# A change to a kernel

A Trainium2 kernel in raw Bass. Each change is traced through the code before it is run; then its result is given, and at the end why.

## The inputs

From the reference program:

~~~python
kernel_name = 'mk_xattn_seq_d1_seqx_r4_8f152c'
~~~

The reference program's inputs, by name, type and shape:

~~~text
x: float32 [8, 512, 256]
ctx_1024: float32 [8, 512, 256]
L0_xattn_scorer_logits: float32 [1, 512]
L0_xattn_ln1_g: float32 [256]
L0_xattn_ln1_b: float32 [256]
L0_xattn_c_attn_w: float32 [256, 768]
L0_xattn_c_attn_b: float32 [768]
L0_xattn_attn_proj_w: float32 [256, 256]
L0_xattn_attn_proj_b: float32 [256]
L0_xattn_lnx_g: float32 [256]
L0_xattn_lnx_b: float32 [256]
L0_xattn_q_attn_w: float32 [256, 256]
L0_xattn_q_attn_b: float32 [256]
L0_xattn_x_kv_w: float32 [256, 512]
L0_xattn_x_kv_b: float32 [512]
L0_xattn_x_proj_w: float32 [256, 256]
L0_xattn_x_proj_b: float32 [256]
L0_xattn_ln2_g: float32 [256]
L0_xattn_ln2_b: float32 [256]
L0_xattn_fc_w: float32 [256, 1024]
L0_xattn_fc_b: float32 [1024]
L0_xattn_mlp_proj_w: float32 [1024, 256]
L0_xattn_mlp_proj_b: float32 [256]
~~~

## The kernel

This version passes the check below. Parts that the changes do not touch are left out, as marked.

~~~python
from contextlib import ExitStack
import numpy as np
import concourse.bass as bass
from concourse import mybir
F32 = mybir.dt.float32
BF16 = mybir.dt.bfloat16
ACT = mybir.ActivationFunctionType
ALU = mybir.AluOpType
AX = mybir.AxisListType
P = 128
NB, T, H = 8, 512, 256
NH = 16
HD = H // NH
INNER = 4 * H
EPS = 1e-5
SCALE = HD ** -0.5
TB = T // P
HC = H // P
FC = INNER // P
GH = 4
NG = NH // GH
HP = NH // HC
VW = HD + 1
VROW = NH * VW + (32 - VW)
NEG = -3.0e38
STACK = 6 * HD
LAST = {"self": 0, "cross": 2}
KMAX = {"self": STACK, "cross": STACK + 3}
KALL = {kind: KMAX[kind] + 2 for kind in KMAX}
PARTS = {"q": (0, 1, 0, 1, 2, 0), "k": (0, 0, 1, 1, 0, 2)}
PAIRS = FC // 2
GELU_CUBIC = 0.044715
TP = 2
COLS = {}
for _name, _n in (("ln1_g", HC), ("ln1_b", HC), ("lnx_g", HC), ("lnx_b", HC), ("ln2_g", HC),
                  ("ln2_b", HC), ("q1", HC), ("k1", HC), ("q2", HC), ("k2", HC), ("fc_b", FC)):
    COLS[_name] = (sum(n for _, n in COLS.values()), _n)
NCOL = sum(n for _, n in COLS.values())
ROWS = ("v1", "proj1", "v2", "proj2", "mlp")
TILES = 3
GT = GH * TILES
BEATS = NG * GT
LEAD = GT + 6
PV_AT, ON_AT, MT_AFTER = {4: (0, 1), 7: (2, 3)}, 10, 2
BEAT = ("M", "S", "PV", "MT", "ON", "plan")
MAX_BANKS, EXP_BANKS = 3, 2
PLAN = {
# ... lines 48 to 55 left out
UNUSUAL = {
# ... lines 57 to 77 left out
EMPTY = (("Y", 0), ("X", NB))
OFFSET = {"L1": 1, "t1": 1, "q1": 1, "k1": 1, "v1": 1, "dq1": 1, "dk1": 1,
# ... lines 80 to 82 left out
FIRST, END = -1, NB + 2
# ... lines 84 to 96 left out
def other(name):
    return name[0] + ("2" if name[1] == "1" else "1")
class Attn:
    def __init__(self, kind, like, i):
        off = 0 if kind == "self" else -1
        self.kind, self.like, self.b = kind, like + off, i + off
        if kind == "self":
            self.n = 0 if self.like == 0 else 2 * self.b - 1
        else:
            self.n = 2 * NB - 1 if self.like == NB - 1 else 2 * self.b + 2
def attention_of(slot, like, i):
    if slot == "X":
        return Attn("self", like, i) if 0 <= like < NB else None
    return Attn("cross", like, i) if 1 <= like <= NB else None
def beside(slot, like, i, way):
    step = way if slot == ("X" if way < 0 else "Y") else 0
    there = ("Y" if slot == "X" else "X", like + step, i + step)
    return beside(*there, way) if there[:2] in EMPTY else there
# ... lines 115 to 117 left out
        def fixed(name, position, part=None):
            at, tile = around[1 + position // BEATS], position % BEATS
            if at is not None:
                yield name, tile if part is None else part, at.like, at.b, at, tile // GT
# ... lines 122 to 136 left out
def is_dense(name):
    return name not in ("M", "S", "PV", "R1", "R2", "R3", "L1", "u", "G", "y", "ma", "dR", "dq1", "dk1", "dq2", "dk2")
# ... lines 139 to 146 left out
    def __init__(self, like):
        self.like, self.within = like, {}
    def after(self, name, part):
        for key in (name, f"{name}.{part}"):
            self.within[key] = self.within.get(key, 0) + 1
    def __call__(self, name):
        return STARTED[self.like].get(name, 0) + self.within.get(name, 0)
def ordered(like, i):
    seen = Seen(like)
    for item in items(like, i):
        yield item, seen
        seen.after(item[0], item[1])
MAX_TILES = ((3,), (2,), (1, 0))
EXP_TILES = ((0,), (1,), (2, 3))
def widths(kind):
    return [min(T, P * (q + 1) + LAST[kind]) for q in range(TB)]
def block_kernel(nc, x, ctx, logits, w_qkv, w_proj1, w_q2, w_kv2, w_proj2, w_fc, w_mlp, cols, rows, out):
    with ExitStack() as stack:
        def sb(name, shape, dt=F32):
            return stack.enter_context(nc.sbuf_tensor(name, shape, dt))
        def sem(name):
            return stack.enter_context(nc.semaphore(name))
        max_scores = stack.enter_context(nc.psum_tensor("max_scores", [P, MAX_BANKS, T], F32))
        scores = stack.enter_context(nc.psum_tensor("scores", [P, EXP_BANKS, T], F32))
        pv_out = stack.enter_context(nc.psum_tensor("pv_out", [P, T], F32))
        dense = stack.enter_context(nc.psum_tensor("dense", [P, 2, T], F32))
        qkv_w = sb("qkv_w", [P, HC, 3 * H])
        proj1_w = sb("proj1_w", [P, HC, H])
        q2_w = sb("q2_w", [P, HC, H])
        kv2_w = sb("kv2_w", [P, HC, 2 * H])
        proj2_w = sb("proj2_w", [P, HC, H])
        fc_w = sb("fc_w", [P, HC, INNER])
        mlp_w = sb("mlp_w", [P, FC, H])
        col = sb("col", [P, NCOL])
        row = sb("row", [P, len(ROWS), H])
        ident = sb("ident", [P, P])
        ident_b = sb("ident_b", [P, P], BF16)
        mask = {"self": sb("mask_self", [P, P], BF16), "cross": sb("mask_cross", [P, P + 2], BF16)}
        minus_half = sb("minus_half", [P, TB])
        x_in = sb("x_in", [P, TB, H])
        hidden1 = sb("hidden1", [P, TB, H])
        hold = sb("hold", [P, TB, H])
        hidden2 = sb("hidden2", [P, TB, H])
        normed = sb("normed", [P, TB, H])
        attn_out = sb("attn_out", [P, TB, H])
        feat_a = sb("feat_a", [P, HC, T])
        feat_b = sb("feat_b", [P, HC, T])
        inner = sb("inner", [P, FC, T])
        key_bias = inner[0:1, 0, :]
        key_rest = inner[0:1, 1:3, :]
        key_parts = inner[0:1, 3:5, :].bitcast(BF16).rearrange("p a (b t) -> p (a b) t", t=T)
        signs_both = inner[0:3, 5, :].bitcast(BF16)
        signs = {"minus": signs_both[:, 0:T], "plus": signs_both[:, T:2 * T]}
        parts = {s: sb(f"parts_{s}", [P, 3, HC, T], BF16) for s in "qk"}
        rest = {s: sb(f"rest_{s}", [P, HC, T]) for s in "qk"}
        gelu_temp = [normed[:].rearrange("p t h -> p (t h)").rearrange("p (c t) -> p c t", t=T), rest["q"][:], rest["k"][:]]
        gelu_temp.append(gelu_temp[0])
        q_stack = [[sb(f"q_stack_{k}{h}", [KALL["cross"], NH // 2, T], BF16) for h in range(2)] for k in range(2)]
        k_stack = [[sb(f"k_stack_{k}{h}", [KALL["cross"], NH // 2, T], BF16) for h in range(2)] for k in range(2)]
        v_ones = [sb(f"v_ones_{k}", [P, TB, VROW]) for k in range(2)]
        row_max = sb("row_max", [P, 2, GH * TB])
        max_parts = sb("max_parts", [P, P], BF16)
        max_rows = sb("max_rows", [2 * GH * TB, P], BF16)
        WMAX = sum(widths("cross"))
        probs = sb("probs", [P, 2 * GH, WMAX])
# ... lines 212 to 218 left out
        shift = sb("shift", [P, TB])
        qkv_loaded = sem("qkv_loaded")
        weights_loaded = sem("weights_loaded")
        params_loaded = sem("params_loaded")
        consts_pool = sem("consts_pool")
        consts_dve = sem("consts_dve")
        const_rows_loaded = sem("const_rows_loaded")
        cross_rows_loaded = sem("cross_rows_loaded")
        x_loaded = sem("x_loaded")
        ctx_loaded = sem("ctx_loaded")
        resid_loaded = sem("resid_loaded")
        out_stored = sem("out_stored")
        stack_loaded = {n: [sem(f"{n}_stacked_{half}") for half in range(2)] for n in ("q1", "k1", "q2", "k2")}
# ... lines 232 to 246 left out
        hi = {n: sem(f"{n}_hi") for n in stack_loaded}
# ... lines 248 to 264 left out
        block = stack.enter_context(nc.Block())
        def wait(eng, sem_, value):
            if not (isinstance(value, int) and value <= 0):
                eng.wait_ge(sem_, value)
        def gate(eng, sem_, value):
            eng.wait_ge(sem_, value)
            eng.sem_inc(gates_passed, 1)
        def iterations(eng, body, after_first=None):
            for like in range(FIRST, END):
                body(like, like)
                if like == FIRST and after_first:
                    after_first()
# ... lines 277 to 287 left out
                return v_ready[name], b * 2 + part + 1
            if name in sum_ready:
                return sum_ready[name], b * 2 + part + 1
            if name == "f":
                return square_ready, b * FC + part + 1
            return out_ready, b * TB + part + 1
        def mask_of(kind, q):
            return mask[kind][:, 0:widths(kind)[q] - P * q]
        def prob_cols(kind):
            at, found = 0, []
            for k in range(TB):
                w = widths(kind)[TB - 1 - k]
                found.append((at, T - w, w))
                at += w
            return found
        @block.sync
        def _(sp):
            sp.dma_start(x_in[:], x[0].rearrange("(t p) h -> p t h", p=P)).then_inc(x_loaded, 16)
            sp.dma_start(col[:], cols).then_inc(params_loaded, 16)
            sp.dma_start(qkv_w[:], w_qkv.rearrange("(c p) n -> p c n", p=P)).then_inc(qkv_loaded, 16)
            sp.dma_start(row[:], rows.partition_broadcast(P)).then_inc(params_loaded, 16)
            sp.dma_start(key_bias[:], logits).then_inc(params_loaded, 16)
            for dst, src in ((proj1_w, w_proj1), (kv2_w, w_kv2), (q2_w, w_q2), (proj2_w, w_proj2),
                             (fc_w, w_fc), (mlp_w, w_mlp)):
                sp.dma_start(dst[:], src.rearrange("(c p) n -> p c n", p=P)).then_inc(weights_loaded, 16)
            sp.wait_ge(consts_pool, POOL_CONSTS)
            for turn_ in range(2):
                for half in range(2):
                    sp.dma_start(k_stack[turn_][half][KMAX["self"]:KALL["self"], :, :],
                                 signs["minus"][0:2, :].unsqueeze(1).to_broadcast([2, NH // 2, T])
                                 ).then_inc(const_rows_loaded, 16)
            def rows_for_cross(n):
                if n == 2:
                    sp.wait_ge(consts_dve, DVE_CONSTS)
                for half in range(2):
                    queries, keys = q_stack[n % 2][half], k_stack[n % 2][half]
                    if n == 2:
                        for dst, src in ((keys[KMAX["cross"]:KALL["cross"], :, :], signs["minus"][0:2, :]),
                                         (queries[STACK:KMAX["cross"], :, :], signs["plus"][:])):
                            sp.dma_start(dst, src.unsqueeze(1).to_broadcast([src.shape[0], NH // 2, T])
                                         ).then_inc(cross_rows_loaded, 16)
                        for r in range(3):
                            sp.dma_start(keys[STACK + r:STACK + r + 1, :, :],
                                         key_parts[0:1, r:r + 1, :].to_broadcast([1, NH // 2, T])).then_inc(cross_rows_loaded, 16)
                    elif n == 2 * NB - 1:
                        sp.dma_start(keys[STACK:KALL["cross"], :, :], k_stack[0][half][STACK:KALL["cross"], :, :]
                                     ).then_inc(cross_rows_loaded, 16)
                        sp.dma_start(queries[STACK:KMAX["cross"], :, :], q_stack[0][half][STACK:KMAX["cross"], :, :]
                                     ).then_inc(cross_rows_loaded, 16)
            def body(like, i):
                for (name, part, blike, b, at, g), seen in ordered(like, i):
                    if name == "dR":
                        wait(sp, resid_ready["R2"], seen("R2"))
                        sp.dma_start(hidden1[:], x[b].rearrange("(t p) h -> p t h", p=P)).then_inc(resid_loaded, 16)
                    if name == "tc" and part == HC - 1 and blike < NB - 1:
                        wait(sp, turned["tc"], (b + 1) * HC)
                        if blike + 2 < NB:
                            sp.dma_start(x_in[:], x[b + 2].rearrange("(t p) h -> p t h", p=P)).then_inc(x_loaded, 16)
                        else:
                            sp.dma_start(x_in[:], ctx[NB - 1].rearrange("(t p) h -> p t h", p=P)).then_inc(ctx_loaded, 16)
                    if name == "t1" and part == HC - 1:
                        wait(sp, turned["t1"], (b + 1) * HC)
                        if blike > 0:
                            sp.dma_start(x_in[:], ctx[b - 1].rearrange("(t p) h -> p t h", p=P)).then_inc(ctx_loaded, 16)
                        else:
                            sp.dma_start(x_in[:], x[1].rearrange("(t p) h -> p t h", p=P)).then_inc(x_loaded, 16)
                    if name in ("dq1", "dk1", "dq2", "dk2"):
                        name = name[1:]
                        kind = "self" if name[1] == "1" else "cross"
                        n = Attn(kind, blike + (kind == "cross"), b + (kind == "cross")).n
                        dst = (q_stack if name[0] == "q" else k_stack)[n % 2][part]
                        if kind == "cross":
                            sp.wait_ge(hi[name], (b + 1) * HC)
                        wait(sp, scores_made, (n - 1) * BEATS - (BEATS // 2 if part == 0 else 0))
                        if name == "k2" and part == 1:
                            rows_for_cross(n)
                        src = parts[name[0]]
                        for p_, ready in ((0, hi), (1, mid), (2, lo)):
                            if ready is not hi or kind == "self":
                                sp.wait_ge(ready[name], (b + 1) * HC)
                            for r, which in enumerate(PARTS[name[0]]):
                                if which == p_:
                                    sp.dma_start(dst[r * HD:(r + 1) * HD, :, :],
                                                 src[part * P // 2:(part + 1) * P // 2, p_].rearrange("p c t -> p (c t)")).then_inc(stack_loaded[name][part], 16)
                    if name == "MT":
                        sp.wait_ge(max_rows_ready, at.n * NG + g + 1)
                        sp.dma_start(q_stack[at.n % 2][g // 2][KMAX[at.kind]:KALL[at.kind], g % 2 * GH:(g % 2 + 1) * GH, :],
                                     max_rows[:]).then_inc(max_loaded, 16)
                    if name == "m":
                        sp.wait_ge(out_ready, b * TB + part + 1)
                        sp.dma_start(out[b, part * P:(part + 1) * P, :], hidden2[:, part, :]).then_inc(out_stored, 16)
            iterations(sp, body)
            sp.wait_ge(out_stored, NB * TB * 16)
        @block.tensor
        def _(pe):
            pe.wait_ge(consts_pool, POOL_CONSTS)
            pe.wait_ge(qkv_loaded, 16)
            def turn(dst, src, part, ready=None, before=0):
                for t in range(TB):
                    if ready and part == 0:
                        pe.wait_ge(ready, before + t + 1)
                    last = pe.transpose(dst[:, t * P:(t + 1) * P], src[:, t, part * P:(part + 1) * P], ident[:])
                return last
            def by_feature(dst, w, at, src):
                for c in range(HC):
                    last = pe.matmul(dst, w[:, c, at:at + P], src[:, c, :], start=(c == 0), stop=(c == HC - 1))
                return last
            def by_token(dst, src, w, at, t, some=range(HC), chunks=HC):
                for c in some:
                    last = pe.matmul(dst, src[:, c, t * P:(t + 1) * P], w[:, c, at:at + H],
                                     start=(c == 0), stop=(c == chunks - 1))
                return last
            def body(like, i):
                k = 0
                recent = [x_ for x_ in items(like - 1, i - 1) if is_dense(x_[0])] if like > FIRST else []
                def claim():
                    if len(recent) >= 2:
                        wait(pe, *released(recent[-2]))
                    return (BEFORE[like] + k) % 2
                for item in items(like, i):
                    name, part, blike, b, at, g = item
                    if name == "M":
                        head, r = part // TILES, part % TILES
                        if part in (0, BEATS // 2):
                            n = "1" if at.kind == "self" else "2"
                            for of in ("q" + n, "k" + n):
                                pe.wait_ge(stack_loaded[of][part // (BEATS // 2)], (at.b + 1) * 6 * 16)
                        if part == 0:
                            if at.kind == "self" and at.like == 0:
                                pe.wait_ge(const_rows_loaded, 4 * 16)
                                pe.wait_ge(consts_dve, 1)
                            if at.n in (2, 2 * NB - 1):
                                pe.wait_ge(cross_rows_loaded, (10 if at.n == 2 else 14) * 16)
                        half, head = head // (NH // 2), head % (NH // 2)
                        queries, keys = q_stack[at.n % 2][half], k_stack[at.n % 2][half]
                        rows_ = KMAX[at.kind]
                        W = widths(at.kind)
                        bank = part % MAX_BANKS
                        wait(pe, max_scores_read, at.n * BEATS + part + 1 - MAX_BANKS)
                        c0 = 0
                        for q in MAX_TILES[r]:
                            pe.matmul(max_scores[:, bank, c0:c0 + W[q]],
                                      queries[0:rows_, head, q * P:(q + 1) * P],
                                      keys[0:rows_, head, 0:W[q]], start=True, stop=False)
                            last = pe.matmul(max_scores[:, bank, c0 + q * P:c0 + W[q]], ident_b[:],
                                             mask_of(at.kind, q), start=False, stop=True)
                            c0 += W[q]
                        last.then_inc(max_scores_made, 1)
                    elif name == "S":
                        head, r = part // TILES, part % TILES
                        if part % GT == 0:
                            pe.wait_ge(max_loaded, (at.n * NG + g + 1) * 16)
                        rows_ = KALL[at.kind]
                        half, head = head // (NH // 2), head % (NH // 2)
                        queries, keys = q_stack[at.n % 2][half], k_stack[at.n % 2][half]
                        wait(pe, exp_done, at.n * BEATS + part + 1 - EXP_BANKS)
                        c0 = 0
                        for kb in EXP_TILES[r]:
                            _, q0, w = prob_cols(at.kind)[kb]
                            last = pe.matmul(scores[:, part % EXP_BANKS, c0:c0 + w],
                                             keys[0:rows_, head, kb * P:(kb + 1) * P],
                                             queries[0:rows_, head, q0:T], start=True, stop=True)
                            c0 += w
                        last.then_inc(scores_made, 1)
                    elif name == "PV":
                        pe.wait_ge(masked, at.n * NH * 2 + (g + 1) * GH * 2 - (TB - 1 - part))
                        if part == 0:
                            if g == 0:
# ... lines 456 to 518 left out
                if like == FIRST:
                    pe.wait_ge(weights_loaded, 6 * 16)
            iterations(pe, body)
        @block.scalar
        def _(act):
            act.wait_ge(consts_pool, POOL_CONSTS)
            nc.scalar.activation(o_turn[:, 0:TB], minus_half[:], ACT.Exp)
            act.wait_ge(params_loaded, 3 * 16)
            def column(name, part):
                at = COLS[name][0] + part
                return col[:, at:at + 1]
            def body(like, i):
                made = BEFORE[like]
                for (name, part, blike, b, at, g), seen in ordered(like, i):
                    if is_dense(name):
                        made = made + 1
                        d = dense[:, (BEFORE[like] + is_first[0]) % 2, :]
                        is_first[0] += 1
                    if name == "S":
                        head, r = part // TILES, part % TILES
                        if part % GT == 0:
                            wait(act, pv_done, at.n * NG + g - 1)
                        cols_ = prob_cols(at.kind)
                        c0, w = cols_[EXP_TILES[r][0]][0], sum(cols_[kb][2] for kb in EXP_TILES[r])
                        act.wait_ge(scores_made, at.n * BEATS + part + 1)
                        nc.scalar.activation(probs[:, head % (2 * GH), c0:c0 + w], scores[:, part % EXP_BANKS, 0:w],
                                             ACT.Exp, scale=SCALE).then_inc(exp_done, 1)
                    elif name == "PV" and part == TB - 1:
                        act.wait_ge(pv_done, at.n * NG + g + 1)
                        nc.scalar.copy(o_turn[:], pv_out[:]).then_inc(o_copied, 1)
                    elif name in ("t1", "tx", "t2"):
                        ln = {"t1": "ln1", "tx": "lnx", "t2": "ln2"}[name]
                        act.wait_ge(dense_made, made)
                        nc.scalar.activation((feat_a if name == "t1" else feat_b)[:, part, :], d, ACT.Identity,
                                             bias=column(ln + "_b", part), scale=column(ln + "_g", part)
                                             ).then_inc(turned[name], 1)
                    elif name in ("tc", "ta1", "ta2"):
                        act.wait_ge(dense_made, made)
                        nc.scalar.copy((feat_a if name == "tc" else feat_b)[:, part, :], d).then_inc(turned[name], 1)
                    elif name in hi:
                        if part == 0:
                            for n in "12":
                                for half in range(2):
                                    wait(act, stack_loaded[name[0] + n][half], seen(f"d{name[0]}{n}.{half}") * 96)
                        act.wait_ge(dense_made, made)
                        nc.scalar.activation(parts[name[0]][:, 0, part, :], d, ACT.Identity,
                                             bias=column(name, part)).then_inc(hi[name], 1)
                    elif name == "f":
                        act.wait_ge(dense_made, made)
                        nc.scalar.activation(inner[:, part, :], d, ACT.Identity,
                                             bias=column("fc_b", part)).then_inc(inner_ready, 1)
                        pair = part // 2
                        if part % 2 == 0:
                            wait(act, gelu_ready, b * PAIRS + (pair == 3))
                            if pair in (1, 2):
                                for n in "12":
                                    wait(act, lo["qk"[pair - 1] + n], seen("qk"[pair - 1] + n))
                        nc.scalar.activation(gelu_temp[pair][:, part % 2, :], d, ACT.Square,
                                             bias=column("fc_b", part)).then_inc(square_ready, 1)
                    elif name == "G":
                        act.wait_ge(cubic_ready, b * FC + 2 * part + 2)
                        nc.scalar.activation(gelu_temp[part], gelu_temp[part], ACT.Tanh,
                                             scale=GELU_CUBIC * (2 / np.pi) ** 0.5).then_inc(tanh_ready, 1)
            is_first = [0]
            def counted(like, i):
                is_first[0] = 0
                body(like, i)
            iterations(act, counted)
        @block.vector
        def _(dve):
            for turn_ in range(2):
                nc.vector.memset(v_ones[turn_][:], 1.0)
            nc.vector.memset(max_parts[:], 0.0)
            dve.wait_ge(consts_pool, POOL_CONSTS)
            nc.vector.tensor_copy(ident_b[:], ident[:]).then_inc(consts_dve, 1)
            def split_key_bias():
                dve.wait_ge(params_loaded, 3 * 16)
# ... lines 596 to 607 left out
            def column(name, part):
                at = COLS[name][0] + part
                return col[:, at:at + 1]
            def bias_row(name):
                return row[:, ROWS.index(name), :]
            def statistics(name, src, b, seen):
                wait(dve, norm_step["t1"], seen("L1") * 4)
                wait(dve, norm_step["tx"], seen("p1.1") * 4)
                wait(dve, norm_step["t2"], seen("p2.1") * 4)
                for t in range(TB):
                    last = nc.vector.bn_stats(stats[:, t, :], src[:, t, :])
                last.then_inc(stats_ready[name], 1)
                gate(dve, stats_ready[name], b + 1)
                for t in range(TB):
                    last = nc.vector.bn_aggr(mean_var[:, t, :], stats[:, t, :])
                last.then_inc(aggr_ready[name], 1)
            def body(like, i):
                made, k = BEFORE[like], 0
                for (name, part, blike, b, at, g), seen in ordered(like, i):
# ... lines 627 to 633 left out
                    elif name == "M":
                        j, r = part // TILES % GH, part % TILES
                        W = widths(at.kind)
# ... lines 637 to 652 left out
                    elif name == "MT":
                        dve.wait_ge(dense_made, made)
                        wait(dve, max_loaded, (at.n * NG + g) * 16)
                        nc.vector.tensor_copy(max_rows[:], d.bitcast(BF16)[0:2 * GH * TB, 0:P]).then_inc(max_rows_ready, 1)
                    elif name == "ON":
                        o = d.rearrange("p (q h e) -> p q h e", q=TB, h=GH)
# ... lines 659 to 665 left out
                    elif name in hi:
                        n = b * HC + part + 1
                        wait(dve, lo[name], b * HC)
                        wait(dve, lo[other(name)], seen(other(name)))
                        dve.wait_ge(hi[name], n)
                        nc.vector.scalar_tensor_tensor(out=rest[name[0]][:, part, :], in0=d, scalar=column(name, part),
                                                       in1=parts[name[0]][:, 0, part, :], op0=ALU.add,
# ... lines 673 to 685 left out
                    elif name in sum_ready:
                        h = hidden1 if name == "p1" else hidden2
                        dve.wait_ge(dense_made, made)
                        if part == 0:
                            dve.wait_ge(resid_ready["R1" if name == "p1" else "R2"], b + 1)
                            if name == "p2":
                                wait(dve, out_stored, seen("m") * 16)
                        hv, rv = (v[:, 2 * part:2 * part + 2, :].rearrange("p t h -> p (t h)")
                                  for v in (h, hidden1 if name == "p1" else hold))
# ... lines 695 to 714 left out
                        nc.vector.scalar_tensor_tensor(out=v, in0=gelu_temp[part], scalar=1.0, in1=v,
                                                       op0=ALU.add, op1=ALU.mult).then_inc(gelu_ready, 1)
            iterations(dve, body, split_key_bias)
        @block.gpsimd
        def _(pool):
            nc.gpsimd.memset(ident[:], 0.0).then_inc(consts_pool, 1)
            for kind in mask:
                nc.gpsimd.memset(mask[kind][:], 0.0).then_inc(consts_pool, 1)
            nc.gpsimd.memset(minus_half[:], -0.5).then_inc(consts_pool, 1)
            nc.gpsimd.memset(signs["minus"][:], -1.0).then_inc(consts_pool, 1)
            nc.gpsimd.memset(signs["plus"][:], 1.0).then_inc(consts_pool, 1)
            pool.wait_ge(consts_pool, 6)
            nc.gpsimd.affine_select(out=ident[:], in_=ident[:], compare_op=ALU.not_equal, fill=1.0, base=0,
                                    pattern=[[-1, P]], channel_multiplier=1).then_inc(consts_pool, 1)
            for kind in mask:
                nc.gpsimd.affine_select(out=mask[kind][:], in_=mask[kind][:], compare_op=ALU.is_ge, fill=NEG,
                                        base=LAST[kind], pattern=[[-1, P + LAST[kind]]],
                                        channel_multiplier=1).then_inc(consts_pool, 1)
            pool.wait_ge(consts_pool, POOL_CONSTS)
            def add_row(dst, src, name):
                return nc.gpsimd.tensor_tensor(dst, src, row[:, ROWS.index(name):ROWS.index(name) + 1, :]
                                               .to_broadcast([P, TB, H]), ALU.add)
            def normalise(name, dst, src, b):
                gate(pool, aggr_ready[name], b + 1)
                nc.gpsimd.tensor_scalar(var_eps[:], mean_var[:, :, 1], EPS, None, ALU.add).then_inc(norm_step[name], 1)
                pool.wait_ge(norm_step[name], b * 4 + 1)
                nc.gpsimd.tensor_tensor(rstd[:], var_eps[:], minus_half[:], ALU.pow).then_inc(norm_step[name], 1)
                pool.wait_ge(norm_step[name], b * 4 + 2)
                nc.gpsimd.tensor_tensor(mean_rstd[:], mean_var[:, :, 0], rstd[:], ALU.mult).then_inc(norm_step[name], 1)
                gate(pool, norm_step[name], b * 4 + 3)
                nc.gpsimd.tensor_scalar(shift[:], mean_rstd[:], -1.0, None, ALU.mult).then_inc(norm_step[name], 1)
                gate(pool, norm_step[name], b * 4 + 4)
                for t in range(TB):
                    nc.gpsimd.tensor_scalar(dst[:, t, :], src[:, t, :], rstd[:, t:t + 1], shift[:, t:t + 1],
                                            ALU.mult, ALU.add).then_inc(norm_ready[name], 1)
            def body(like, i):
                for (name, part, blike, b, at, g), seen in ordered(like, i):
                    if name == "R2":
                        pool.wait_ge(sum_ready["p1"], (b + 1) * TP)
                        wait(pool, sum_ready["p2"], seen("p2"))
                        add_row(hold[:], hidden1[:], "proj2").then_inc(resid_ready["R2"], 1)
                    elif name == "R1":
                        if blike == 0:
                            pool.wait_ge(params_loaded, 3 * 16)
                        pool.wait_ge(resid_loaded, (b + 1) * 16)
                        add_row(hidden1[:], hidden1[:], "proj1").then_inc(resid_ready["R1"], 1)
                    elif name == "L1":
                        normalise("t1", x_in, x_in, b)
                    elif name == "p1" and part == 1:
                        wait(pool, gelu_ready, seen("y"))
                        wait(pool, turned["t2"], seen("t2"))
                        normalise("tx", normed, hidden1, b)
                    elif name == "p2" and part == 1:
                        wait(pool, turned["tx"], seen("tx"))
                        normalise("t2", normed, hidden2, b)
                    elif name == "R3":
                        pool.wait_ge(norm_ready["t2"], (b + 1) * TB)
                        add_row(hidden2[:], hidden2[:], "mlp").then_inc(resid_ready["R3"], 1)
                    elif name in lo:
                        pool.wait_ge(mid[name], b * HC + part + 1)
                        nc.gpsimd.tensor_tensor(parts[name[0]][:, 2, part, :], rest[name[0]][:, part, :],
                                                parts[name[0]][:, 1, part, :], ALU.subtract).then_inc(lo[name], 1)
                    elif name == "S" and part % (2 * TILES) >= TILES:
                        gate(pool, exp_done, at.n * BEATS + part + 1)
                        s0 = (part // TILES - 1) % (2 * GH)
                        for kb in EXP_TILES[part % TILES]:
                            c0, q0, _ = prob_cols(at.kind)[kb]
                            v = probs[:, s0:s0 + 2, c0:c0 + P]
                            nc.gpsimd.affine_select(out=v, in_=v, compare_op=ALU.is_ge, fill=0.0,
                                                    base=q0 - kb * P + LAST[at.kind], pattern=[[0, 2], [1, P]],
                                                    channel_multiplier=-1).then_inc(masked, 1)
            iterations(pool, body)
DVE_CONSTS = 7
POOL_CONSTS = 9
def kernel(x, ctx_1024, L0_xattn_scorer_logits, L0_xattn_ln1_g, L0_xattn_ln1_b, L0_xattn_c_attn_w,
           L0_xattn_c_attn_b, L0_xattn_attn_proj_w, L0_xattn_attn_proj_b, L0_xattn_lnx_g, L0_xattn_lnx_b,
           L0_xattn_q_attn_w, L0_xattn_q_attn_b, L0_xattn_x_kv_w, L0_xattn_x_kv_b, L0_xattn_x_proj_w,
           L0_xattn_x_proj_b, L0_xattn_ln2_g, L0_xattn_ln2_b, L0_xattn_fc_w, L0_xattn_fc_b,
           L0_xattn_mlp_proj_w, L0_xattn_mlp_proj_b):
    import concourse.bacc as bacc
    from concourse.bass_utils import run_bass_kernel_spmd
    def split_order(w):
        lead = w.shape[:-1]
        w = w.reshape(*lead, 2, HP // 2, HC, HD)
        return np.moveaxis(w, (-4, -3, -2, -1), (-3, -1, -4, -2)).reshape(*lead, H)
    def by_partition(v):
        return np.reshape(v, (-1, P)).T
    qkv, qkv_b = np.asarray(L0_xattn_c_attn_w), np.asarray(L0_xattn_c_attn_b)
    kv, kv_b = np.asarray(L0_xattn_x_kv_w), np.asarray(L0_xattn_x_kv_b)
    q2, q2_b = np.asarray(L0_xattn_q_attn_w), np.asarray(L0_xattn_q_attn_b)
    columns = {"ln1_g": L0_xattn_ln1_g, "ln1_b": L0_xattn_ln1_b, "lnx_g": L0_xattn_lnx_g,
               "lnx_b": L0_xattn_lnx_b, "ln2_g": L0_xattn_ln2_g, "ln2_b": L0_xattn_ln2_b,
               "q1": split_order(qkv_b[:H]), "k1": split_order(qkv_b[H:2 * H]), "q2": split_order(q2_b),
               "k2": split_order(kv_b[:H]), "fc_b": L0_xattn_fc_b}
    arrays = {
        "in_x": x, "in_ctx": ctx_1024, "in_logits": L0_xattn_scorer_logits,
        "in_w_qkv": np.concatenate([split_order(qkv[:, :H]), split_order(qkv[:, H:2 * H]), qkv[:, 2 * H:]], 1),
        "in_w_proj1": L0_xattn_attn_proj_w,
        "in_w_q2": split_order(q2),
        "in_w_kv2": np.concatenate([split_order(kv[:, :H]), kv[:, H:]], 1),
        "in_w_proj2": L0_xattn_x_proj_w, "in_w_fc": L0_xattn_fc_w, "in_w_mlp": L0_xattn_mlp_proj_w,
        "in_cols": np.concatenate([by_partition(np.asarray(columns[n])) for n in COLS], 1),
        "in_rows": np.stack([qkv_b[2 * H:], np.asarray(L0_xattn_attn_proj_b), kv_b[H:],
                             np.asarray(L0_xattn_x_proj_b), np.asarray(L0_xattn_mlp_proj_b)]),
    }
    arrays = {n: np.ascontiguousarray(a) for n, a in arrays.items()}
    nc = bacc.Bacc("TRN2", target_bir_lowering=False, num_devices=1, dynamic_dma_scratch_size=1024)
    args = [nc.dram_tensor(n, a.shape, mybir.dt.from_np(a.dtype), kind="ExternalInput").ap()
            for n, a in arrays.items()]
    args.append(nc.dram_tensor("out_y", (NB, T, H), F32, kind="ExternalOutput").ap())
    block_kernel(nc, *args)
    return run_bass_kernel_spmd(nc, [arrays], core_ids=[0]).results[0]["out_y"]
~~~

## The check

Each version is built for the chip and then run in the instruction-level simulator with its race detector on. The run must end, and the outputs must be finite and agree with the reference within bounds. A version can fail by a data race, a semaphore race, a deadlock, NaN or inf, wrong values, a read of memory that it has not written, or a refusal by the build. The simulator fills memory that was never written with NaN and refuses most reads of bytes that still belong to an earlier tile.

## Change 1, to the kernel above

~~~diff
--- before.py
+++ after.py
@@ -22,11 +22,16 @@
 HP = NH // HC
 VW = HD + 1
 VROW = NH * VW + (32 - VW)
-NEG = -3.0e38
 STACK = 6 * HD
 LAST = {"self": 0, "cross": 2}
-KMAX = {"self": STACK, "cross": STACK + 3}
-KALL = {kind: KMAX[kind] + 2 for kind in KMAX}
+KMAX = STACK + 3
+KALL = KMAX + 2
+STEP = 5
+STEPS = -(-(P - 1) // STEP)
+KSTEP = KALL + STEPS
+STEP_Q = [2.0 ** (50 - 25 * i) for i in range(STEP)]
+STEP_K = [-2.0 ** (25 * j - 52) for j in range(1, STEP + 1)]
+LOADS = {"q": 7, "k": 6}
 PARTS = {"q": (0, 1, 0, 1, 2, 0), "k": (0, 0, 1, 1, 0, 2)}
 PAIRS = FC // 2
 GELU_CUBIC = 0.044715
@@ -181,7 +186,7 @@
         row = sb("row", [P, len(ROWS), H])
         ident = sb("ident", [P, P])
         ident_b = sb("ident_b", [P, P], BF16)
-        mask = {"self": sb("mask_self", [P, P], BF16), "cross": sb("mask_cross", [P, P + 2], BF16)}
+        no_max = sb("no_max", [2, P], BF16)
         minus_half = sb("minus_half", [P, TB])
         x_in = sb("x_in", [P, TB, H])
         hidden1 = sb("hidden1", [P, TB, H])
@@ -195,14 +200,17 @@
         key_bias = inner[0:1, 0, :]
         key_rest = inner[0:1, 1:3, :]
         key_parts = inner[0:1, 3:5, :].bitcast(BF16).rearrange("p a (b t) -> p (a b) t", t=T)
+        step_q = inner[0:STEPS, 6, :].bitcast(BF16)[:, 0:T]
+        no_bias = inner[0:3, 6, :].bitcast(BF16)[:, T:2 * T]
+        step_k = inner[0:STEPS, 7, :].bitcast(BF16)[:, 0:LAST["cross"] + T]
         signs_both = inner[0:3, 5, :].bitcast(BF16)
         signs = {"minus": signs_both[:, 0:T], "plus": signs_both[:, T:2 * T]}
         parts = {s: sb(f"parts_{s}", [P, 3, HC, T], BF16) for s in "qk"}
         rest = {s: sb(f"rest_{s}", [P, HC, T]) for s in "qk"}
         gelu_temp = [normed[:].rearrange("p t h -> p (t h)").rearrange("p (c t) -> p c t", t=T), rest["q"][:], rest["k"][:]]
         gelu_temp.append(gelu_temp[0])
-        q_stack = [[sb(f"q_stack_{k}{h}", [KALL["cross"], NH // 2, T], BF16) for h in range(2)] for k in range(2)]
-        k_stack = [[sb(f"k_stack_{k}{h}", [KALL["cross"], NH // 2, T], BF16) for h in range(2)] for k in range(2)]
+        q_stack = [[sb(f"q_stack_{k}{h}", [KSTEP, NH // 2, T], BF16) for h in range(2)] for k in range(2)]
+        k_stack = [[sb(f"k_stack_{k}{h}", [KSTEP, NH // 2, T], BF16) for h in range(2)] for k in range(2)]
         v_ones = [sb(f"v_ones_{k}", [P, TB, VROW]) for k in range(2)]
         row_max = sb("row_max", [P, 2, GH * TB])
         max_parts = sb("max_parts", [P, P], BF16)
@@ -222,7 +230,7 @@
         params_loaded = sem("params_loaded")
         consts_pool = sem("consts_pool")
         consts_dve = sem("consts_dve")
-        const_rows_loaded = sem("const_rows_loaded")
+        const_rows_loaded = [sem(f"const_rows_loaded_{turn_}") for turn_ in range(2)]
         cross_rows_loaded = sem("cross_rows_loaded")
         x_loaded = sem("x_loaded")
         ctx_loaded = sem("ctx_loaded")
@@ -291,8 +299,8 @@
             if name == "f":
                 return square_ready, b * FC + part + 1
             return out_ready, b * TB + part + 1
-        def mask_of(kind, q):
-            return mask[kind][:, 0:widths(kind)[q] - P * q]
+        def mask_from(kind, q):
+            return 0 if q == 0 else P * q + LAST[kind]
         def prob_cols(kind):
             at, found = 0, []
             for k in range(TB):
@@ -307,33 +315,35 @@
             sp.dma_start(qkv_w[:], w_qkv.rearrange("(c p) n -> p c n", p=P)).then_inc(qkv_loaded, 16)
             sp.dma_start(row[:], rows.partition_broadcast(P)).then_inc(params_loaded, 16)
             sp.dma_start(key_bias[:], logits).then_inc(params_loaded, 16)
-            for dst, src in ((proj1_w, w_proj1), (kv2_w, w_kv2), (q2_w, w_q2), (proj2_w, w_proj2),
-                             (fc_w, w_fc), (mlp_w, w_mlp)):
-                sp.dma_start(dst[:], src.rearrange("(c p) n -> p c n", p=P)).then_inc(weights_loaded, 16)
-            sp.wait_ge(consts_pool, POOL_CONSTS)
-            for turn_ in range(2):
+            def load(*weights):
+                for dst, src in weights:
+                    sp.dma_start(dst[:], src.rearrange("(c p) n -> p c n", p=P)).then_inc(weights_loaded, 16)
+            load((proj1_w, w_proj1), (kv2_w, w_kv2), (q2_w, w_q2))
+            def constant_rows(turn_):
                 for half in range(2):
-                    sp.dma_start(k_stack[turn_][half][KMAX["self"]:KALL["self"], :, :],
-                                 signs["minus"][0:2, :].unsqueeze(1).to_broadcast([2, NH // 2, T])
-                                 ).then_inc(const_rows_loaded, 16)
+                    queries, keys = q_stack[turn_][half], k_stack[turn_][half]
+                    for dst, src in ((queries[STACK:KMAX, :, :], signs["plus"][:]), (keys[STACK:KMAX, :, :], no_bias),
+                                     (keys[KMAX:KALL, :, :], signs["minus"][0:2, :]),
+                                     (queries[KALL:KSTEP, :, :], step_q),
+                                     (keys[KALL:KSTEP, :, :], step_k[:, LAST["cross"]:LAST["cross"] + T])):
+                        sp.dma_start(dst, src.unsqueeze(1).to_broadcast([src.shape[0], NH // 2, T])
+                                     ).then_inc(const_rows_loaded[turn_], 16)
             def rows_for_cross(n):
                 if n == 2:
                     sp.wait_ge(consts_dve, DVE_CONSTS)
                 for half in range(2):
-                    queries, keys = q_stack[n % 2][half], k_stack[n % 2][half]
+                    keys = k_stack[n % 2][half]
                     if n == 2:
-                        for dst, src in ((keys[KMAX["cross"]:KALL["cross"], :, :], signs["minus"][0:2, :]),
-                                         (queries[STACK:KMAX["cross"], :, :], signs["plus"][:])):
-                            sp.dma_start(dst, src.unsqueeze(1).to_broadcast([src.shape[0], NH // 2, T])
-                                         ).then_inc(cross_rows_loaded, 16)
                         for r in range(3):
                             sp.dma_start(keys[STACK + r:STACK + r + 1, :, :],
                                          key_parts[0:1, r:r + 1, :].to_broadcast([1, NH // 2, T])).then_inc(cross_rows_loaded, 16)
+                        sp.dma_start(keys[KALL:KSTEP, :, :], step_k[:, 0:T].unsqueeze(1).to_broadcast([STEPS, NH // 2, T])
+                                     ).then_inc(cross_rows_loaded, 16)
                     elif n == 2 * NB - 1:
-                        sp.dma_start(keys[STACK:KALL["cross"], :, :], k_stack[0][half][STACK:KALL["cross"], :, :]
+                        sp.dma_start(keys[STACK:KSTEP, :, :], k_stack[0][half][STACK:KSTEP, :, :]
                                      ).then_inc(cross_rows_loaded, 16)
-                        sp.dma_start(queries[STACK:KMAX["cross"], :, :], q_stack[0][half][STACK:KMAX["cross"], :, :]
-                                     ).then_inc(cross_rows_loaded, 16)
+            sp.wait_ge(consts_pool, POOL_CONSTS)
+            constant_rows(0)
             def body(like, i):
                 for (name, part, blike, b, at, g), seen in ordered(like, i):
                     if name == "dR":
@@ -365,13 +375,20 @@
                         for p_, ready in ((0, hi), (1, mid), (2, lo)):
                             if ready is not hi or kind == "self":
                                 sp.wait_ge(ready[name], (b + 1) * HC)
+                            if name[0] == "q" and ready is hi:
+                                sp.dma_start(dst[KMAX:KALL, :, :].rearrange("r h (t p) -> r (h t) p", p=P),
+                                             no_max[:].unsqueeze(1).to_broadcast([2, NH // 2 * TB, P])
+                                             ).then_inc(stack_loaded[name][part], 16)
                             for r, which in enumerate(PARTS[name[0]]):
                                 if which == p_:
                                     sp.dma_start(dst[r * HD:(r + 1) * HD, :, :],
                                                  src[part * P // 2:(part + 1) * P // 2, p_].rearrange("p c t -> p (c t)")).then_inc(stack_loaded[name][part], 16)
+                        if n == 0 and name == "k1" and part == 1:
+                            constant_rows(1)
+                            load((proj2_w, w_proj2), (fc_w, w_fc), (mlp_w, w_mlp))
                     if name == "MT":
                         sp.wait_ge(max_rows_ready, at.n * NG + g + 1)
-                        sp.dma_start(q_stack[at.n % 2][g // 2][KMAX[at.kind]:KALL[at.kind], g % 2 * GH:(g % 2 + 1) * GH, :],
+                        sp.dma_start(q_stack[at.n % 2][g // 2][KMAX:KALL, g % 2 * GH:(g % 2 + 1) * GH, :],
                                      max_rows[:]).then_inc(max_loaded, 16)
                     if name == "m":
                         sp.wait_ge(out_ready, b * TB + part + 1)
@@ -411,33 +428,35 @@
                         if part in (0, BEATS // 2):
                             n = "1" if at.kind == "self" else "2"
                             for of in ("q" + n, "k" + n):
-                                pe.wait_ge(stack_loaded[of][part // (BEATS // 2)], (at.b + 1) * 6 * 16)
+                                pe.wait_ge(stack_loaded[of][part // (BEATS // 2)], (at.b + 1) * LOADS[of[0]] * 16)
                         if part == 0:
-                            if at.kind == "self" and at.like == 0:
-                                pe.wait_ge(const_rows_loaded, 4 * 16)
+                            if at.n < 2:
+                                pe.wait_ge(const_rows_loaded[at.n], 10 * 16)
+                            if at.n == 0:
                                 pe.wait_ge(consts_dve, 1)
                             if at.n in (2, 2 * NB - 1):
-                                pe.wait_ge(cross_rows_loaded, (10 if at.n == 2 else 14) * 16)
+                                pe.wait_ge(cross_rows_loaded, (8 if at.n == 2 else 10) * 16)
                         half, head = head // (NH // 2), head % (NH // 2)
                         queries, keys = q_stack[at.n % 2][half], k_stack[at.n % 2][half]
-                        rows_ = KMAX[at.kind]
                         W = widths(at.kind)
                         bank = part % MAX_BANKS
                         wait(pe, max_scores_read, at.n * BEATS + part + 1 - MAX_BANKS)
                         c0 = 0
                         for q in MAX_TILES[r]:
-                            pe.matmul(max_scores[:, bank, c0:c0 + W[q]],
-                                      queries[0:rows_, head, q * P:(q + 1) * P],
-                                      keys[0:rows_, head, 0:W[q]], start=True, stop=False)
-                            last = pe.matmul(max_scores[:, bank, c0 + q * P:c0 + W[q]], ident_b[:],
-                                             mask_of(at.kind, q), start=False, stop=True)
+                            m0 = mask_from(at.kind, q)
+                            if m0 > 0:
+                                pe.matmul(max_scores[:, bank, c0:c0 + m0],
+                                          queries[0:KMAX, head, q * P:(q + 1) * P],
+                                          keys[0:KMAX, head, 0:m0], start=True, stop=True)
+                            last = pe.matmul(max_scores[:, bank, c0 + m0:c0 + W[q]],
+                                             queries[0:KSTEP, head, q * P:(q + 1) * P],
+                                             keys[0:KSTEP, head, m0:W[q]], start=True, stop=True)
                             c0 += W[q]
                         last.then_inc(max_scores_made, 1)
                     elif name == "S":
                         head, r = part // TILES, part % TILES
                         if part % GT == 0:
                             pe.wait_ge(max_loaded, (at.n * NG + g + 1) * 16)
-                        rows_ = KALL[at.kind]
                         half, head = head // (NH // 2), head % (NH // 2)
                         queries, keys = q_stack[at.n % 2][half], k_stack[at.n % 2][half]
                         wait(pe, exp_done, at.n * BEATS + part + 1 - EXP_BANKS)
@@ -445,8 +464,8 @@
                         for kb in EXP_TILES[r]:
                             _, q0, w = prob_cols(at.kind)[kb]
                             last = pe.matmul(scores[:, part % EXP_BANKS, c0:c0 + w],
-                                             keys[0:rows_, head, kb * P:(kb + 1) * P],
-                                             queries[0:rows_, head, q0:T], start=True, stop=True)
+                                             keys[0:KALL, head, kb * P:(kb + 1) * P],
+                                             queries[0:KALL, head, q0:T], start=True, stop=True)
                             c0 += w
                         last.then_inc(scores_made, 1)
                     elif name == "PV":
@@ -559,7 +578,7 @@
                         if part == 0:
                             for n in "12":
                                 for half in range(2):
-                                    wait(act, stack_loaded[name[0] + n][half], seen(f"d{name[0]}{n}.{half}") * 96)
+                                    wait(act, stack_loaded[name[0] + n][half], seen(f"d{name[0]}{n}.{half}") * LOADS[name[0]] * 16)
                         act.wait_ge(dense_made, made)
                         nc.scalar.activation(parts[name[0]][:, 0, part, :], d, ACT.Identity,
                                              bias=column(name, part)).then_inc(hi[name], 1)
@@ -718,18 +737,25 @@
         @block.gpsimd
         def _(pool):
             nc.gpsimd.memset(ident[:], 0.0).then_inc(consts_pool, 1)
-            for kind in mask:
-                nc.gpsimd.memset(mask[kind][:], 0.0).then_inc(consts_pool, 1)
+            for zero in (no_max[:], no_bias, step_q, step_k):
+                nc.gpsimd.memset(zero, 0.0).then_inc(consts_pool, 1)
             nc.gpsimd.memset(minus_half[:], -0.5).then_inc(consts_pool, 1)
             nc.gpsimd.memset(signs["minus"][:], -1.0).then_inc(consts_pool, 1)
             nc.gpsimd.memset(signs["plus"][:], 1.0).then_inc(consts_pool, 1)
-            pool.wait_ge(consts_pool, 6)
+            pool.wait_ge(consts_pool, 8)
             nc.gpsimd.affine_select(out=ident[:], in_=ident[:], compare_op=ALU.not_equal, fill=1.0, base=0,
                                     pattern=[[-1, P]], channel_multiplier=1).then_inc(consts_pool, 1)
-            for kind in mask:
-                nc.gpsimd.affine_select(out=mask[kind][:], in_=mask[kind][:], compare_op=ALU.is_ge, fill=NEG,
-                                        base=LAST[kind], pattern=[[-1, P + LAST[kind]]],
-                                        channel_multiplier=1).then_inc(consts_pool, 1)
+            for n, fill in enumerate(STEP_Q):
+                v = step_q.rearrange("p (t q) -> p t q", q=P)
+                pool.wait_ge(consts_pool, 9 + n)
+                nc.gpsimd.affine_select(out=v, in_=v, compare_op=ALU.not_equal, fill=fill, base=-n,
+                                        pattern=[[0, TB], [1, P]], channel_multiplier=-STEP).then_inc(consts_pool, 1)
+            for n, fill in enumerate([STEP_K[-1]] + STEP_K[:-1]):
+                v = step_k[:, LAST["cross"]:].rearrange("p (t k) -> p t k", k=P)
+                pool.wait_ge(consts_pool, 9 + STEP + n)
+                compare, base, way = (ALU.is_ge, STEP - 1, 1) if n == 0 else (ALU.not_equal, -n, -1)
+                nc.gpsimd.affine_select(out=v, in_=v, compare_op=compare, fill=fill, base=base,
+                                        pattern=[[0, TB], [-way, P]], channel_multiplier=way * STEP).then_inc(consts_pool, 1)
             pool.wait_ge(consts_pool, POOL_CONSTS)
             def add_row(dst, src, name):
                 return nc.gpsimd.tensor_tensor(dst, src, row[:, ROWS.index(name):ROWS.index(name) + 1, :]
@@ -785,7 +811,7 @@
                                                     channel_multiplier=-1).then_inc(masked, 1)
             iterations(pool, body)
 DVE_CONSTS = 7
-POOL_CONSTS = 9
+POOL_CONSTS = 9 + 2 * STEP
 def kernel(x, ctx_1024, L0_xattn_scorer_logits, L0_xattn_ln1_g, L0_xattn_ln1_b, L0_xattn_c_attn_w,
            L0_xattn_c_attn_b, L0_xattn_attn_proj_w, L0_xattn_attn_proj_b, L0_xattn_lnx_g, L0_xattn_lnx_b,
            L0_xattn_q_attn_w, L0_xattn_q_attn_b, L0_xattn_x_kv_w, L0_xattn_x_kv_b, L0_xattn_x_proj_w,
~~~

### Trace

1. The hunks in order.
 - Constants: NEG goes. KMAX=96+3=99, KALL=101, STEP=5, STEPS=ceil(127/5)=26, KSTEP=127. STEP_Q is 2^50, 2^25, 1, 2^-25, 2^-50. STEP_K is -2^-27, -2^-2, -2^23, -2^48, -2^73. LOADS is q 7, k 6.
 - Two masks give way to `no_max` [2,P]. `step_q`, `no_bias` and `step_k` are views of `inner` chunks 6 and 7. Stacks grow to 127 partitions.
 - `const_rows_loaded` becomes two semaphores; `mask_of` becomes `mask_from`.
 - SP: weights load in two halves; `constant_rows(turn_)` and `rows_for_cross` are rewritten; the q load gains a `no_max` DMA; turn 1 is set up after the first k1 load.
 - PE: new waits, and two matmuls on disjoint columns in M. ACT: the wait scales by LOADS. Pool: new memsets and selects; POOL_CONSTS=19.

2. Pool count. The memsets are ident 1, four zeros 5, minus_half 6, minus 7, plus 8, which matches `wait_ge(consts_pool, 8)`. The ident select gives 9. The q selects wait 9..13 and end at 14; the k selects wait 14..18 and end at 19 = POOL_CONSTS. Each in-place select waits for its predecessor, so the chain is ordered.

3. Aliasing. `step_k` is [26, 514] bf16 in chunk 7 (1024 bf16 wide). `no_bias` is columns 512..1023 of chunk 6 on partitions 0..2; `step_q` is columns 0..511. `signs` use chunk 5, key parts chunks 3 and 4. These are disjoint. Does an f write to `inner` overtake a DMA that reads these constants? `constant_rows(1)` is issued after k1 half 1 of n=0, before M part 36 of n=0. PE waits for `const_rows_loaded[1]` at n=1 and `cross_rows_loaded` at n=2 part 0. The first f belongs to the MLP of batch 0, after cross attention 0, which has n=2 by `2 * self.b + 2`. Its p2 needs all PV of n=2, so both sets have landed. ACT's f waits on `dense_made`, which follows these PE waits. Closed.

4. Is n=1 the second self attention? b=1: n=2*1-1=1. b=0 cross: n=2; b=2: n=3. The last self has n=13, cross 6 n=14, cross 7 (like 8, b=7) n=15=2*NB-1. Thus odd buffers serve self except n=15, and even buffers serve cross except n=0.

5. Constant rows. Ten DMAs per turn: two halves times five, matching `10 * 16` per semaphore. Cross n=2: three key parts plus one step row per half is 8; n=15 adds one per half, 10. These match the waits. For n=2, rows KMAX:KALL stay -1 from turn 0, and queries STACK:KMAX stay +1. For n=15, STACK:KSTEP of turn 0 is copied, 31 rows. The copy into turn 1 writes rows 96..126 of keys. Do old readers finish? It is issued after `scores_made >= (n-1)*BEATS`, at part 1: n=14 wholly scored, hence n=13's M and S are complete, since PE goes in order. For n=2, the wait is 1*48 scores, so n=0 is done.
 Does PE in n=0 M read k rows before the n=2 overwrite? M precedes S in the same attention, so the same wait covers it.

6. Correct 5: BEATS = NG*GT = 4*12 = 48, and `GT` = GH*TILES = 12. Part 0 and part 24 gate the halves, so the earlier claim that part 36 follows is really part 24. For part 0 q and k loads, SP waits `scores_made >= (n-1)*48 - 24`, so half 0 of n-2 and even of n-1 is done. However `rows_for_cross` writes both halves at k2 part 1, while M part 0 of n waits on `cross_rows_loaded`. Can dk2.1 precede M 0 in schedule, and does its wait on `scores_made` (n-1)*48 hold up M 0? The passing code has that same wait on those lines, unchanged in position, and `LEAD`=18 beats overlaps S of n-1 with M of n. For n=2, M part 0 runs GT+6=18 beats before S of n starts, so S of n-1 has up to 18 beats left. The wait is satisfied at scores of n-1 = 48, which lie after M 0 in PE order if LEAD holds. That would hang unless the formula means otherwise: `(n - 1) * BEATS` counts attentions 0..n-2, that is n-1 attentions. So it requires attention n-2 done, which is earlier. For part 0 half of n-2 suffices. Step 5's "n=14 wholly scored" should be n=13 scored, and "n=0 done" is exact. Closed without a hang.

7. `constant_rows(1)` placement. It is queued after dk1.1 of n=0, which waits `lo` of k1, before M of n=0 second half. SP continues. Second-half weights: PE's `weights_loaded, 6*16` follows like=FIRST. SP must reach n=0's dk1.1 within like FIRST. OFFSET for dk1 is 1, so at like=-1 the dk1 item carries blike 0. `if n == 0` uses b=0, met in FIRST. PE's FIRST body needs `weights_loaded` no earlier in the printed lines; lines 456 to 518 are unseen. The `load` rearrangement order changes the value only through the full count 96, so no partial wait is visible.

8. Does the first `no_max` load race? For each q load, SP writes zeros to dst[96+3:101] of one half: 8 heads × 4 × 128 = 8×512 columns, matching `[2, NH//2*TB, P]`. It waits `hi` (self; earlier for cross), then after the `scores_made` wait, so S of n-2 that reads those rows is done. MT later writes max rows there after `max_rows_ready`, whose M items waited for stack_loaded at 7*16 per batch. Group g in half g//2: MT for g=0 lands in half 0 while M of g=1, half 0, runs. Heads differ: the MT DMA writes heads g%2*4..+4, and M for those heads has been read via `max_scores_made`. M of other heads reads other columns. Closed on data. ACT's wait scales with LOADS, 7*16 and 6*16.

9. M now reads KMAX:KALL in rows 0:127. q rows 99..100 are zero, k rows -1, product zero. `no_max` is finite: memset first. S reads 0:101. Does a stale max from n-2 affect anything? It is cleared per load. `max_rows` shape is unchanged.

10. Step arithmetic. q row s holds at query p=5s+n value STEP_Q[n] (p - n - 5s = 0), base -n, multiplier -5. k select first: 5s+4-k>=0 keeps 0, else fills STEP_K[4], so k>=5s+5 gets -2^73. Then n=1..4: `base=-n`, way=-1: pattern +1, multiplier -5: k=5s+n gets STEP_K[n-1]. For p=5s+n, k=5s+j, the product is -2^(50-25n+25j-52) = -2^(25(j-n)-2). For j=n+1: -2^23; for j=n: -0.25; for j<n: at most 2^-27. The diagonal is shifted by -0.25: does the max change much? It only serves as a shift, within 0.25·SCALE. For later k the fill is at most -2^(50-25n+73), with j=5: n=0: -2^123, n=4: -2^23. All are finite bf16. Query 127 has s=25, n=2; key 127 is covered by s=25 at most. k of a next group: for n=4, j=5 constant -2^23. Good; adding scores at scale ~10 keeps -8e6.

11. Cross shift. step_k[0:T] starts two earlier: column c holds k=c-2, with zeros in columns 0..1, periodic by 128. Block q starts at m0=128q+2 where the value is k=0, and runs to W=min(512,128(q+1)+2), 128 columns (126 for q=3). q=0 starts at 0 with 130 columns: first two zero, then k=0..127. LAST=2 permits key ≤ query+2; key c means k=c-2 ≤ p. Correct. Self: m0=128q, and q=0 gives 0. For cross q=1, columns 0..129 use only KMAX rows; correct.

12. PSUM widths. Tile groups (3), (2), (1,0): cross 512, 386, 258+130=388; all fit one bank. Each matmul has start=True on disjoint columns and never accumulates later, which the PSUM page of the Trainium skill permits, since `first_mm` clears bits and not data.

13. Partition legality. DMA destinations start at 96, 99 and 101; engine memsets on `inner` start at 0. The K=127 matmul operands begin at 0. `ident_b` persists for MT perhaps, under the `consts_dve` wait at n=0. Stacks' free bytes do not grow and masks shrink.

14. Key parts. `split_key_bias` is partly left out and writes chunks 0..4; it does not visibly touch 6 or 7. Key bias rows for n=1,3 remain `no_bias`. Turn 0's keys for n=0 use zero bias. The riskiest access is the `no_max` DMA over max rows, closed by `wait(sp, scores_made, ...)`; the next is reading `inner` 6 and 7 late, closed by `const_rows_loaded` and `cross_rows_loaded` before any f. No fault remains, so a pass is forecast, with residual risk in the half-written schedule.

Verdict before the run: it passes the check (chance of passing: 77 in 100).

### Result

The version passed the check. It also gave the right result on a Trainium2 chip.

## Why change 1 passed

A near version failed with a semaphore race:

~~~text
SemaphoreRace: SP (I-126) increments semaphore 112:q1_stacked_0 from 112 to 128 and is not ordered after Activation (I-9247)'s wait for it >= 112, which can be met by SP (I-73) (incremented it to 16), SP (I-75) (incremented it to 32), SP (I-76) (incremented it to 48), SP (I-77) (incremented it to 64), SP (I-79) (incremented it to 80), SP (I-80) (incremented it to 96), SP (I-82) (incremented it to 112) and also by SP (I-75) (incremented it to 32), SP (I-76) (incremented it to 48), SP (I-77) (incremented it to 64), SP (I-79) (incremented it to 80), SP (I-80) (incremented it to 96), SP (I-82) (incremented it to 112) and this update: on hardware the wait may pass after either.
~~~

From that version to this one:

~~~diff
--- before.py
+++ after.py
@@ -373,11 +373,11 @@
                             rows_for_cross(n)
                         src = parts[name[0]]
-                        if name[0] == "q":
-                            sp.dma_start(dst[KMAX:KALL, :, :].rearrange("r h (t p) -> r (h t) p", p=P),
-                                         no_max[:].unsqueeze(1).to_broadcast([2, NH // 2 * TB, P])
-                                         ).then_inc(stack_loaded[name][part], 16)
                         for p_, ready in ((0, hi), (1, mid), (2, lo)):
                             if ready is not hi or kind == "self":
                                 sp.wait_ge(ready[name], (b + 1) * HC)
+                            if name[0] == "q" and ready is hi:
+                                sp.dma_start(dst[KMAX:KALL, :, :].rearrange("r h (t p) -> r (h t) p", p=P),
+                                             no_max[:].unsqueeze(1).to_broadcast([2, NH // 2 * TB, P])
+                                             ).then_inc(stack_loaded[name][part], 16)
                             for r, which in enumerate(PARTS[name[0]]):
                                 if which == p_:
~~~

The fragile place is the new `no_max` DMA, a seventh increment of `stack_loaded[name][part]`. ACT waits on that semaphore for `seen(...) * LOADS[name[0]] * 16`, 7*16 = 112 after one batch, before it overwrites `parts`.

In the near version the DMA stood ahead of `sp.wait_ge(ready[name], (b + 1) * HC)`. For q1 the printed lines of that load put only the `scores_made` wait before it, and for n=1 that value is at most (1-1)*48 = 0, so `wait` skips it. SP could then issue the next batch's `no_max` before ACT had passed its wait. The message fits: I-73, likely the first `no_max`, then 3 hi, 2 mid and 1 lo loads make 112. I-126, likely the next `no_max`, goes to 128, and without I-73 the other six plus I-126 also make 112.

Here the DMA follows the `hi` wait. ACT increments `hi` only after its own `stack_loaded` wait, so the increment is ordered after it. Cross loads already wait on `hi` earlier. The rule comes from the message; the DMA page of the Trainium skill likewise warns that DMAs sharing one semaphore can satisfy a wait before an earlier one has landed. The near version on a chip: not run.

The trace in hindsight. Step 8 came nearest: it noted that the load "waits `hi` (self; earlier for cross)", yet closed only "on data" and never asked whether another batch's increment could meet ACT's wait. Step 14 credits `wait(sp, scores_made, ...)` with closing the `no_max` access; that covers old readers of the stack rows, while the `hi` wait orders the increments. Step 6 is false in "even of n-1 is done": (n-1)*48-24 reaches only half of n-2. Its correction of step 5's "n=14 wholly scored" to n=13 is right, as is its correction of step 3's "part 36" to 24. Step 10's "The diagonal is shifted by -0.25" is too broad: `STEP_K` starts at j=1, so for p=5s (n=0) the key k=5s keeps zero and its score is not shifted. Step 7 rested on partly left-out lines for schedule and weights, and step 14 on unseen `split_key_bias`; the pass fits both. The counts 112, 96, 160, 128 and POOL_CONSTS=19 recount.

To carry over. When a DMA increment is added to a semaphore reused by every batch, check that the next batch's first increment is ordered after each wait on the previous total, or after the increments which that wait counted; a gate that protects the data alone may not order that increment.
